# Four residual graph-network layers over 64 graphs, with fast matrix products

A Trainium2 kernel in Tile, and a series of changes to it. Each change is traced through the code, then its result is given.

For each of 64 graphs the kernel loads features and adjacency, then runs four layers, each a normalisation, an aggregation over neighbours and a projection by seven block products added back into `xs`. Python first records every step as an `Op` with an engine, a duration and the ops it depends on, found from the keys that it reads and writes. `Plan.place` simulates the engines, starts an op when its dependencies and buffers allow, and gives each `Buffered` tile a numbered slot that is free again once all ops naming the tile are placed. `emit` then issues the ops sorted by planned start, and each slot is a tag of its own with `bufs=1` in the `sb` or `ps` pool. The weight blocks that the products use and their block sums stay in `const`; matmul results pass through eight `ps` slots.

## The inputs

The reference program's inputs, by name, type and shape:

~~~text
x: float32 [64, 256, 512]
adj: float32 [64, 256, 256]
L0_gnn_W: float32 [512, 512]
L0_gnn_a: float32 [1024, 1]
L1_gnn_kernel: float32 [512, 512]
L1_gnn_bias: float32 [512]
L2_gnn_kernel: float32 [512, 512]
L3_gnn_W: float32 [512, 1024]
~~~

## The kernel

This version passes the check below.

~~~python
import math
from contextlib import ExitStack
import concourse.bass as bass
import concourse.tile as tile
from concourse import mybir
from concourse._compat import with_exitstack
from concourse.masks import make_identity
F32 = mybir.dt.float32
AF = mybir.ActivationFunctionType
ALU = mybir.AluOpType
AX = mybir.AxisListType
P = 128
EPS_LN = 1e-5
EPS_DEG = 1e-6
ALPHA = 0.2
NEG_INF = -9000000000000000.0
HOP = 0.25
APART = 12.0
SPARE = 0.3
A11, A12, A22, S1, S2, S4, S3 = range(7)
B11, B21, B22, T1, T2, T3, T4N = range(7)
class Op:
    def __init__(self, eng, us, fn, tiles, due, urgent):
        self.eng, self.us, self.fn, self.tiles = eng, us, fn, tiles
        self.due, self.urgent = due, urgent
        self.deps, self.heirs = set(), set()
class Plan:
    def __init__(self):
        self.ops, self.writer, self.readers = [], {}, {}
    def add(self, eng, us, fn, reads, writes, tiles, due, urgent):
        op = Op(eng, us, fn, tiles, due, urgent)
        for k in reads:
            op.deps |= self.writer.get(k, set())
        for k in writes:
            op.deps |= self.writer.get(k, set()) | self.readers.get(k, set())
        for k in reads:
            self.readers.setdefault(k, set()).add(op)
        for k in writes:
            self.writer[k] = {op}
            self.readers[k] = set()
        self.ops.append(op)
        return op
    def place(self, buffers):
        for i, op in enumerate(self.ops):
            op.at, op.waits, op.ready = i, len(op.deps), 0.0
            for d in op.deps:
                d.heirs.add(op)
            for t in op.tiles:
                t.uses += 1
        for op in reversed(self.ops):
            for h in op.heirs:
                op.due = min(op.due, h.due - (HOP if h.eng != op.eng else 0.0))
            op.due -= op.us
        free = {op.eng: 0.0 for op in self.ops}
        waiting = {e: [op for op in self.ops if op.eng == e and not op.waits] for e in free}
        slots = {tag: [0.0] * n for tag, n in buffers.items()}
        def buffers_for(op):
            at, got = 0.0, {}
            for t in op.tiles:
                for t in [t] + t.partners:
                    if t.slot is None and t not in got:
                        held = [k for u, k in got.items() if u.tag == t.tag]
                        best = min(
                            (s, k) for k, s in enumerate(slots[t.tag] + [math.inf])
                            if k not in held
                        )
                        if best[0] == math.inf:
                            return None
                        at, got[t] = max(at, best[0] + HOP), best[1]
            return (at if got else 0.0), got
        for _ in self.ops:
            choice = None
            for eng, ops in waiting.items():
                here = None
                for op in ops:
                    got = buffers_for(op)
                    if got is None:
                        continue
                    ready = max(op.ready, got[0])
                    spare = SPARE if eng == "PE" else 0.0
                    rank = (max(free[eng], ready + spare), not op.urgent, op.due, op.at)
                    if here is None or rank < here[0]:
                        here = (rank, max(free[eng], ready), op, got[1])
                if here and (choice is None or (here[1], here[0]) < (choice[1], choice[0])):
                    choice = here
            assert choice, "no instruction can start"
            _, start, op, got = choice
            waiting[op.eng].remove(op)
            op.start, end = start, start + op.us
            free[op.eng] = start + op.us / 3 if op.eng == "DMA" else end
            for t, k in got.items():
                t.slot = k
                slots[t.tag][k] = math.inf
            for t in op.tiles:
                t.uses -= 1
                t.last = max(t.last, end)
                if not t.uses:
                    slots[t.tag][t.slot] = t.last
            for h in op.heirs:
                h.waits -= 1
                h.ready = max(h.ready, end + (HOP if h.eng != op.eng else 0.0))
                if not h.waits:
                    waiting[h.eng].append(h)
    def emit(self):
        for op in sorted(self.ops, key=lambda op: (op.start, op.at)):
            op.fn()
class Buffered:
    def __init__(self, shape, tag, name):
        self.shape, self.tag, self.name = shape, tag, name
        self.uses, self.slot, self.last, self.tile, self.partners = 0, None, 0.0, None, []
@with_exitstack
def kernel_body(
    ctx: ExitStack,
    tc: tile.TileContext,
    x: bass.AP,
    adj: bass.AP,
    w0: bass.AP,
    a0: bass.AP,
    w1: bass.AP,
    b1: bass.AP,
    w2: bass.AP,
    w3: bass.AP,
    out: bass.AP,
):
    nc = tc.nc
    B, N, F = x.shape
    O = w0.shape[1]
    NC = N // P
    FC = F // P
    FH = FC // 2
    OH = O // 2
    PSUM = bass.MemoryType.PSUM
    assert NC == 2
    const = ctx.enter_context(tc.tile_pool(name="const", bufs=1))
    sb = ctx.enter_context(tc.tile_pool(name="sb", bufs=1))
    ps = ctx.enter_context(tc.tile_pool(name="ps", bufs=1, space=PSUM))
    plan = Plan()
    class Tiles:
        def __init__(self, name, due):
            self.name, self.due, self.tiles = name, due, {}
        def declare(self, name, shape, pool=None, tag=None):
            tag = pool or tag or name
            self.tiles[name] = Buffered(shape, tag, f"{name}_{self.name}")
        def together(self, first, second):
            self.tiles[first].partners.append(self.tiles[second])
        def __getitem__(self, name):
            t = self.tiles[name]
            if t.tile is None:
                t.tile = (ps if t.tag == "ps" else sb).tile(
                    t.shape, F32, tag=f"{t.tag}{t.slot}", bufs=1, name=t.name
                )
            return t.tile
        def op(self, eng, us, fn, reads=(), writes=(), urgent=False):
            if eng == "DMA":
                us = 2.0 + us / 150.0
            named = [k.split(".")[0] for k in list(reads) + list(writes)]
            tiles = [self.tiles[n] for n in dict.fromkeys(named) if n in self.tiles]
            mine = lambda ks: [k if k[0] == "=" else (self.name, k) for k in ks]
            plan.add(eng, us, lambda: fn(self), mine(reads), mine(writes), tiles, self.due, urgent)
    ident = const.tile([P, P], F32, name="ident")
    eye = const.tile([P, NC, N], F32, name="eye")
    minus_half = const.tile([P, NC], F32, name="minus_half")
    bias = const.tile([P, O], F32, name="bias")
    wa = const.tile([P, 2, F], F32, name="wa")
    wb = [const.tile([P, 7, FH, OH], F32, name=f"wb{n}") for n in range(5)]
    def spread(to, col):
        nc.tensor.transpose(to, col.to_broadcast([P, P]), ident)
    def constants():
        op = Tiles("c", 0.0).op
        op("POOL", 0.6, lambda g: make_identity(nc, ident), (), ["=ident"])
        op("POOL", 0.1, lambda g: nc.gpsimd.memset(minus_half, -0.5), (), ["=half"])
        def put_eye(g):
            nc.gpsimd.memset(eye, 0.0)
            for c in range(NC):
                nc.gpsimd.tensor_copy(eye[:, c, c * P : (c + 1) * P], ident)
        op("POOL", 1.1, put_eye, ["=ident"], ["=eye"])
        op("DMA", 256, lambda g: nc.sync.dma_start(
            bias, b1.rearrange("(u o) -> u o", u=1).to_broadcast([P, O])), (), ["=bias"])
    def logit_weights():
        me = Tiles("l", 0.0)
        op, declare = me.op, me.declare
        declare("wa_col", [P, 2, FC])
        for k in range(FC):
            declare(f"w0{k}", [P, O], tag="junk")
            op("DMA", 256, lambda g, k=k: nc.sync.dma_start(
                g[f"w0{k}"], w0[k * P : (k + 1) * P, :]), (), [f"w0{k}"])
        for j in range(2):
            declare(f"a{j}", [P, O], tag="off")
            op("DMA", 256, lambda g, j=j: nc.sync.dma_start(
                g[f"a{j}"],
                a0[j * O : (j + 1) * O, :].rearrange("o u -> u o").to_broadcast([P, O])),
               (), [f"a{j}"])
        for k in range(FC):
            for j in range(2):
                declare(f"junk{j}{k}", [P, O], tag="junk")
                op("DVE", 0.77, lambda g, j=j, k=k: nc.vector.scalar_tensor_tensor(
                    g[f"junk{j}{k}"], g[f"w0{k}"], 1.0, g[f"a{j}"], ALU.mult, ALU.mult,
                    accum_out=g["wa_col"][:, j, k : k + 1]),
                   [f"w0{k}", f"a{j}"], [f"junk{j}{k}", f"wa_col.{j}"])
        for j in range(2):
            declare(f"pw{j}", [P, F], "ps")
            def go(g, j=j):
                for k in range(FC):
                    spread(g[f"pw{j}"][:, k * P : (k + 1) * P], g["wa_col"][:, j, k : k + 1])
            op("PE", 0.6, go, [f"wa_col.{j}", "=ident"], [f"pw{j}"])
            op("ACT", 0.59, lambda g, j=j: nc.scalar.copy(wa[:, j, :], g[f"pw{j}"]),
               [f"pw{j}"], [f"=wa{j}"])
    def weight_sums(op, n, b12):
        w = wb[n]
        key = lambda i: b12 if i is None else f"=wb{n}.{i}"
        part = lambda g, i: g[b12] if i is None else w[:, i]
        for to, i, j in ((T1, None, B11), (T2, B22, T1), (T3, B22, None), (T4N, B21, T2)):
            op("POOL", 1.28, lambda g, to=to, i=i, j=j: nc.gpsimd.tensor_tensor(
                w[:, to], part(g, i), part(g, j), ALU.subtract),
               [key(i), key(j)], [key(to)])
    def weight(n, w):
        me = Tiles(f"w{n}", 0.0)
        me.declare("b12", [P, FH, OH], tag="b12")
        for at, i, j in ((B11, 0, 0), (None, 0, 1), (B22, 1, 1), (B21, 1, 0)):
            block = w[i * FH * P : (i + 1) * FH * P, j * OH : (j + 1) * OH].rearrange(
                "(k p) o -> p k o", p=P
            )
            me.op("DMA", 256, lambda g, at=at, block=block: nc.sync.dma_start(
                g["b12"] if at is None else wb[n][:, at], block),
                  (), ["b12" if at is None else f"=wb{n}.{at}"])
        weight_sums(me.op, n, "b12")
    def last_weight():
        me = Tiles("w3", 0.0)
        op, declare = me.op, me.declare
        for n in range(2):
            declare(f"b12_{n}", [P, FH, OH], tag="b12")
        for c in range(O // P):
            j, o = divmod(c * P, OH)
            declare(f"w3n{c}", [P, 2 * F], tag="h")
            op("DMA", 512, lambda g, c=c: nc.sync.dma_start(
                g[f"w3n{c}"], w3[c * P : (c + 1) * P, :]), (), [f"w3n{c}"])
            for n in range(2):
                for i in range(NC):
                    pw = f"pw{c}{n}{i}"
                    declare(pw, [P, FH, P], "ps")
                    def go(g, c=c, n=n, i=i, pw=pw):
                        for k in range(FH):
                            f0 = n * F + (i * FH + k) * P
                            nc.tensor.transpose(
                                g[pw][:, k], g[f"w3n{c}"][:, f0 : f0 + P], ident
                            )
                    op("PE", 0.23, go, [f"w3n{c}", "=ident"], [pw])
                    at = (B21 if i else B11) if j == 0 else (B22 if i else None)
                    key = f"b12_{n}" if at is None else f"=wb{3 + n}.{at}"
                    op("ACT", 0.38, lambda g, n=n, at=at, o=o, pw=pw: nc.scalar.copy(
                        (g[f"b12_{n}"] if at is None else wb[3 + n][:, at])[:, :, o : o + P],
                        g[pw]), [pw], [key])
        for n in range(2):
            weight_sums(op, 3 + n, f"b12_{n}")
    def quarter(t, i, j):
        return t[:, i, j * OH : (j + 1) * OH]
    def graph(b):
        me = Tiles(str(b), APART * b)
        op, declare, together = me.op, me.declare, me.together
        XS = ["xs.00", "xs.01", "xs.10", "xs.11"]
        declare("xs", [P, NC, F])
        declare("a_nat", [P, NC, N])
        op("DMA", 512, lambda g: nc.sync.dma_start(
            g["xs"], x[b].rearrange("(c p) f -> p c f", p=P)), (), XS)
        op("DMA", 256, lambda g: nc.sync.dma_start(
            g["a_nat"], adj[b].rearrange("(c p) m -> p c m", p=P)), (), ["a_nat"])
        def norm(l, scale=None):
            st, mv, rs, nb, h = (f"{n}{l}" for n in ("stats", "mv", "rstd", "nb", "h"))
            declare(st, [P, NC, 6], tag="stats")
            declare(mv, [P, NC, 2], tag="mv")
            declare(rs, [P, NC], tag="rstd")
            declare(nb, [P, NC], tag="nb")
            declare(h, [P, NC, F], tag="h")
            for c in range(NC):
                op("DVE", 0.69, lambda g, c=c: nc.vector.bn_stats(g[st][:, c, :], g["xs"][:, c, :]),
                   XS[2 * c : 2 * c + 2], [f"{st}.{c}"])
                op("DVE", 0.18, lambda g, c=c: nc.vector.bn_aggr(g[mv][:, c, :], g[st][:, c, :]),
                   [f"{st}.{c}"], [f"{mv}.{c}"])
            op("POOL", 0.31, lambda g: nc.gpsimd.tensor_scalar_add(g[rs], g[mv][:, :, 1], EPS_LN),
               [f"{mv}.0", f"{mv}.1"], [rs])
            op("POOL", 0.72, lambda g: nc.gpsimd.tensor_tensor(g[rs], g[rs], minus_half, ALU.pow),
               [rs, "=half"], [rs])
            if scale is not None:
                op("DVE", 0.2, lambda g: nc.vector.tensor_tensor(g[rs], g[rs], g[scale], ALU.mult),
                   [rs, scale], [rs])
            op("DVE", 0.3, lambda g: nc.vector.scalar_tensor_tensor(
                g[nb], g[mv][:, :, 0], -1.0, g[rs], ALU.mult, ALU.mult),
               [f"{mv}.0", f"{mv}.1", rs], [nb])
            for c in range(NC):
                op("ACT", 0.81, lambda g, c=c: nc.scalar.activation(
                    g[h][:, c, :], g["xs"][:, c, :], AF.Relu, bias=g[nb][:, c : c + 1],
                    scale=g[rs][:, c : c + 1]), XS[2 * c : 2 * c + 2] + [nb, rs], [f"{h}.{c}"])
        def left_sums(lo, hi, xw, tag):
            declare(xw, [P, 7, FH, P], tag=tag)
            put = lambda *n: [f"{xw}.{i}" for i in n]
            op("ACT", 0.59, lambda g: nc.scalar.copy(
                g[xw][:, A12 : A22 + 1].rearrange("p h k n -> p k h n"),
                g[hi].rearrange("p k (h n) -> p k h n", h=NC)), [hi], put(A12, A22), urgent=True)
            op("ACT", 0.38, lambda g: nc.scalar.copy(g[xw][:, A11], g[lo][:, :, :P]),
               [lo], put(A11), urgent=True)
            op("DVE", 0.43, lambda g: nc.vector.tensor_tensor(
                g[xw][:, S1], g[lo][:, :, P:], g[xw][:, A22], ALU.add),
               [lo] + put(A22), put(S1), urgent=True)
            op("DVE", 0.43, lambda g: nc.vector.tensor_tensor(
                g[xw][:, S2], g[xw][:, S1], g[xw][:, A11], ALU.subtract),
               put(S1, A11), put(S2), urgent=True)
            for i, o in ((A22, S3), (A12, S4)):
                op("POOL", 0.85, lambda g, i=i, o=o: nc.gpsimd.tensor_tensor(
                    g[xw][:, o], g[xw][:, i], g[xw][:, S2], ALU.subtract),
                   put(i, S2), put(o), urgent=True)
        def aggregate(h, moving, l):
            for half in range(2):
                pt = f"pt{l}_{half}"
                declare(pt, [P, FH, N], "ps")
                def go(g, half=half, pt=pt):
                    for kk in range(FH):
                        k = half * FH + kk
                        for c in range(NC):
                            nc.tensor.matmul(
                                g[pt][:, kk, :],
                                lhsT=g[h][:, c, k * P : (k + 1) * P],
                                rhs=g[moving][:, c, :],
                                start=(c == 0),
                                stop=(c == NC - 1),
                            )
                op("PE", 1.73, go, [f"{h}.0", f"{h}.1", moving], [pt])
            together(f"pt{l}_0", f"pt{l}_1")
            left_sums(f"pt{l}_0", f"pt{l}_1", f"xw{l}", "xw")
        PLACE = {(0, 0): 0, (0, 1): 1, (1, 1): 2}
        def project(operands, l, keep, keep_us, total, last):
            kept = f"c{l}"
            declare(kept, [P, 3, OH], tag="c")
            for t in "zyv":
                declare(f"p{t}{l}", [P, OH], "ps")
            def product(bank, left, right, start):
                t = f"p{bank}{l}"
                ends = len(operands) * FH - 1
                def go(g):
                    for i, (xw, n_w) in enumerate(operands):
                        for k in range(FH):
                            at = i * FH + k
                            nc.tensor.matmul(
                                g[t],
                                lhsT=g[xw][:, left, k],
                                rhs=wb[n_w][:, right, k],
                                start=start and at == 0,
                                stop=at == ends,
                                skip_group_check=True,
                            )
                op("PE", 0.864 * len(operands), go,
                   [f"{xw}.{left}" for xw, _ in operands] + [f"=wb{n_w}.{right}" for _, n_w in operands]
                   + ([] if start else [t]), [t])
            def snap(bank, i, j):
                eng, fn = keep(i, j)
                at = PLACE[i, j]
                op(eng, keep_us, lambda g: fn(g, g[kept][:, at], g[f"p{bank}{l}"]),
                   [f"p{bank}{l}", "=bias"], [f"{kept}.{i}{j}"], urgent=True)
            def add(bank, i, j):
                at = PLACE[i, j]
                op("DVE", total[0], lambda g: total[1](g, i, g[kept][:, at], g[f"p{bank}{l}"]),
                   [f"p{bank}{l}", f"{kept}.{i}{j}"], [f"{kept}.{i}{j}"], urgent=True)
            product("z", A11, B11, True)
            snap("z", 0, 0)
            product("v", S1, T1, True)
            product("z", S2, T2, False)
            snap("z", 0, 1)
            product("y", A12, B21, True)
            add("y", 0, 0)
            product("z", S3, T3, False)
            snap("z", 1, 1)
            add("v", 1, 1)
            product("z", A22, T4N, False)
            last(f"pz{l}")
            product("v", S4, B22, False)
            add("v", 0, 1)
        def plain_keep(i, j):
            return "ACT", lambda g, to, block: nc.scalar.copy(to, block)
        plain_total = (0.43, lambda g, i, to, block: nc.vector.tensor_tensor(to, block, to, ALU.add))
        def both(t):
            return t[:, 0:2].rearrange("p a o -> p (a o)")
        def pieces(l):
            kept = f"c{l}"
            return (
                (1, "xs.10", lambda g: g[f"pz{l}"], [f"pz{l}"], lambda g: quarter(g["xs"], 1, 0), ["xs.10"], 256),
                (1, "xs.11", lambda g: g[kept][:, 2], [f"{kept}.11"], lambda g: quarter(g["xs"], 1, 1), ["xs.11"], 256),
                (0, "xs.0", lambda g: both(g[kept]), [f"{kept}.00", f"{kept}.01"], lambda g: g["xs"][:, 0, :], ["xs.00", "xs.01"], 512),
            )
        declare("pa", [P, NC, N], "ps")
        def transpose_a(g):
            for m in range(NC):
                for c in range(NC):
                    nc.tensor.transpose(
                        g["pa"][:, m, c * P : (c + 1) * P],
                        g["a_nat"][:, c, m * P : (m + 1) * P], ident
                    )
        op("PE", 0.45, transpose_a, ["a_nat", "=ident"], ["pa"])
        declare("aT", [P, NC, N])
        op("ACT", 0.59, lambda g: nc.scalar.copy(g["aT"], g["pa"]), ["pa"], ["aT"], urgent=True)
        declare("deg", [P, NC])
        declare("dh", [P, NC])
        declare("rdeg", [P, NC])
        norm(0)
        op("DVE", 0.67, lambda g: nc.vector.tensor_reduce(g["deg"], g["a_nat"], AX.X, ALU.add),
           ["a_nat"], ["deg"])
        op("POOL", 0.36, lambda g: nc.gpsimd.tensor_scalar_add(g["dh"], g["deg"], 1.0), ["deg"], ["dh"])
        op("POOL", 0.72, lambda g: nc.gpsimd.tensor_tensor(g["dh"], g["dh"], minus_half, ALU.pow),
           ["dh", "=half"], ["dh"])
        op("DVE", 0.18, lambda g: nc.vector.tensor_scalar_max(g["rdeg"], g["deg"], EPS_DEG),
           ["deg"], ["rdeg"])
        op("DVE", 0.18, lambda g: nc.vector.reciprocal(g["rdeg"], g["rdeg"]), ["rdeg"], ["rdeg"])
        declare("lg", [P, 2, NC])
        for j in range(2):
            for c in range(NC):
                declare(f"junk{j}{c}", [P, F], tag="junk")
                op("DVE", 0.77, lambda g, j=j, c=c: nc.vector.scalar_tensor_tensor(
                    g[f"junk{j}{c}"], g["h0"][:, c, :], 1.0, wa[:, j, :], ALU.mult, ALU.mult,
                    accum_out=g["lg"][:, j, c : c + 1]),
                   [f"h0.{c}", f"=wa{j}"], [f"junk{j}{c}", f"lg.{j}{c}"])
        declare("pl", [P, N], "ps")
        def spread_logits(g):
            for c in range(NC):
                spread(g["pl"][:, c * P : (c + 1) * P], g["lg"][:, 0, c : c + 1])
        op("PE", 0.23, spread_logits, ["lg.00", "lg.01", "=ident"], ["pl"])
        declare("e", [P, NC, N], tag="mva")
        for c in range(NC):
            op("ACT", 0.47, lambda g, c=c: nc.scalar.activation(
                g["e"][:, c, :], g["pl"], AF.Identity, bias=g["lg"][:, 1, c : c + 1]),
               ["pl", f"lg.1{c}"], [f"e.{c}"], urgent=True)
        E = ["e.0", "e.1"]
        declare("off", [P, NC, N])
        op("DVE", 0.48, lambda g: nc.vector.tensor_scalar(
            g["off"], g["aT"], 0.5, NEG_INF, ALU.is_le, ALU.mult), ["aT"], ["off"])
        op("DVE", 0.69, lambda g: nc.vector.scalar_tensor_tensor(
            g["e"], g["e"], ALPHA, g["e"], ALU.mult, ALU.max), E, E)
        op("DVE", 0.69, lambda g: nc.vector.scalar_tensor_tensor(
            g["e"], g["aT"], 0.5, g["e"], ALU.is_gt, ALU.mult), E + ["aT"], E)
        op("DVE", 0.69, lambda g: nc.vector.tensor_tensor(g["e"], g["e"], g["off"], ALU.add),
           E + ["off"], E)
        declare("top", [P, NC])
        op("DVE", 0.68, lambda g: nc.vector.tensor_reduce(g["top"], g["e"], AX.X, ALU.max, negate=True),
           E, ["top"])
        declare("den", [P, NC])
        for c in range(NC):
            op("ACT", 0.69, lambda g, c=c: nc.scalar.activation(
                g["e"][:, c, :], g["e"][:, c, :], AF.Exp, bias=g["top"][:, c : c + 1],
                accum_out=g["den"][:, c : c + 1]), [f"e.{c}", "top"], [f"e.{c}", f"den.{c}"])
        op("DVE", 0.17, lambda g: nc.vector.reciprocal(g["den"], g["den"]),
           ["den.0", "den.1"], ["den.0", "den.1"])
        for c in range(NC):
            op("DVE", 0.37, lambda g, c=c: nc.vector.tensor_scalar_mul(
                g["e"][:, c, :], g["e"][:, c, :], g["den"][:, c : c + 1]),
               [f"e.{c}", f"den.{c}"], [f"e.{c}", "e"])
        aggregate("h0", "e", 0)
        def elu0(i, key, y, y_keys, to, to_keys, n, tag):
            us = 0.42 if n == 256 else 0.61
            ex = f"ex{tag}"
            declare(ex, [P, n], tag=f"ex{n}")
            op("ACT", us, lambda g: nc.scalar.activation(g[ex], y(g), AF.Relu, scale=-1.0),
               y_keys, [ex], urgent="pz0" in y_keys)
            op("ACT", us, lambda g: nc.scalar.activation(g[ex], g[ex], AF.Exp, scale=-1.0), [ex], [ex])
            us = 0.43 if n == 256 else 0.69
            op("DVE", us, lambda g: nc.vector.scalar_tensor_tensor(
                to(g), y(g), 0.0, to(g), ALU.max, ALU.add), y_keys + to_keys, to_keys,
               urgent="pz0" in y_keys)
            op("DVE", us, lambda g: nc.vector.scalar_tensor_tensor(
                to(g), g[ex], -1.0, to(g), ALU.add, ALU.add), [ex] + to_keys, to_keys)
        first, second, third = pieces(0)
        project([("xw0", 0)], 0, plain_keep, 0.38, plain_total, lambda _: elu0(*first, "a"))
        elu0(*second, "b")
        elu0(*third, "c")
        norm(1, "dh")
        declare("ahT", [P, NC, N], tag="mva")
        op("POOL", 1.28, lambda g: nc.gpsimd.tensor_tensor(g["ahT"], g["aT"], eye, ALU.add),
           ["aT", "=eye"], ["ahT"])
        aggregate("h1", "ahT", 1)
        def scaled(g, i, to, block, j):
            nc.vector.scalar_tensor_tensor(
                to, block, g["dh"][:, i : i + 1], bias[:, j * OH : (j + 1) * OH], ALU.mult, ALU.add
            )
        def scaled_keep(i, j):
            return "DVE", lambda g, to, block: scaled(g, i, to, block, j)
        scaled_total = (0.49, lambda g, i, to, block: nc.vector.scalar_tensor_tensor(
            to, block, g["dh"][:, i : i + 1], to, ALU.mult, ALU.add))
        def relu_add(i, key, y, y_keys, to, to_keys, n):
            op("DVE", 0.43 if n == 256 else 0.69, lambda g: nc.vector.scalar_tensor_tensor(
                to(g), y(g), 0.0, to(g), ALU.max, ALU.add), y_keys + to_keys, to_keys,
               urgent="pz3" in y_keys)
        first, second, third = pieces(1)
        def last1(pz):
            declare("v1", [P, OH], tag="ex256")
            op("DVE", 0.49, lambda g: scaled(g, 1, g["v1"], g[pz], 0), [pz, "=bias"], ["v1"], urgent=True)
            relu_add(1, "xs.10", lambda g: g["v1"], ["v1"], first[4], first[5], 256)
        project([("xw1", 1)], 1, scaled_keep, 0.49, scaled_total, last1)
        relu_add(*second)
        relu_add(*third)
        norm(2)
        declare("mask", [P, NC])
        for c in range(NC):
            declare(f"junkm{c}", [P, F], tag="junk")
            op("ACT", 0.91, lambda g, c=c: nc.scalar.activation(
                g[f"junkm{c}"], g["xs"][:, c, :], AF.Abs, bias=g["xs"][:, c, 0:1], scale=-1.0,
                accum_out=g["mask"][:, c : c + 1]),
               XS[2 * c : 2 * c + 2], [f"junkm{c}", f"mask.{c}"])
        op("DVE", 0.17, lambda g: nc.vector.tensor_scalar(g["mask"], g["mask"], 0.0, None, ALU.is_gt),
           ["mask.0", "mask.1"], ["mask.0", "mask.1"])
        aggregate("h2", "aT", 2)
        def masked(i, key, y, y_keys, to, to_keys, n, tag):
            v = f"v2{tag}"
            declare(v, [P, n], tag=f"ex{n}")
            op("ACT", 0.5 if n == 256 else 0.72, lambda g: nc.scalar.activation(
                g[v], y(g), AF.Relu, scale=g["mask"][:, i : i + 1]), y_keys + [f"mask.{i}"], [v],
               urgent="pz2" in y_keys)
            op("DVE", 0.43 if n == 256 else 0.69, lambda g: nc.vector.tensor_tensor(
                to(g), g[v], to(g), ALU.add), [v] + to_keys, to_keys)
        first, second, third = pieces(2)
        project([("xw2", 2)], 2, plain_keep, 0.38, plain_total, lambda _: masked(*first, "a"))
        masked(*second, "b")
        masked(*third, "c")
        norm(3)
        declare("pr", [P, N], "ps")
        def spread_rdeg(g):
            for c in range(NC):
                spread(g["pr"][:, c * P : (c + 1) * P], g["rdeg"][:, c : c + 1])
        op("PE", 0.23, spread_rdeg, ["rdeg", "mv3.0", "=ident"], ["pr"])
        for c in range(NC):
            op("DVE", 0.43, lambda g, c=c: nc.vector.tensor_tensor(
                g["aT"][:, c, :], g["aT"][:, c, :], g["pr"], ALU.mult), ["pr", "aT"],
               ["aT", f"aT3.{c}"], urgent=True)
        for half in range(2):
            ph = f"ph_{half}"
            declare(ph, [P, FH, N], "ps")
            def transpose_h(g, half=half, ph=ph):
                for kk in range(FH):
                    k = half * FH + kk
                    for c in range(NC):
                        nc.tensor.transpose(
                            g[ph][:, kk, c * P : (c + 1) * P],
                            g["h3"][:, c, k * P : (k + 1) * P], ident
                        )
            op("PE", 0.45, transpose_h, ["h3.0", "h3.1", "=ident"], [ph])
        together("ph_0", "ph_1")
        left_sums("ph_0", "ph_1", "hw", "hw")
        aggregate("h3", "aT", 3)
        project([("hw", 3), ("xw3", 4)], 3, plain_keep, 0.38, plain_total,
                lambda _: relu_add(*pieces(3)[0]))
        _, second, third = pieces(3)
        relu_add(*second)
        relu_add(*third)
        op("DMA", 512, lambda g: nc.sync.dma_start(
            out[b].rearrange("(c p) f -> p c f", p=P), g["xs"]), XS, [])
    constants()
    logit_weights()
    weight(0, w0)
    weight(1, w1)
    weight(2, w2)
    last_weight()
    for b in range(B):
        graph(b)
    buffers = dict(
        xs=5, a_nat=2, aT=5, h=5, mva=4, xw=4, hw=1, c=3, off=2, junk=4, b12=1, ex256=3, ex512=2,
        wa_col=1, ps=8,
    )
    for tag in ("stats", "mv", "rstd", "nb", "deg", "dh", "rdeg", "lg", "top", "den", "mask"):
        buffers[tag] = 6
    plan.place(buffers)
    with tc.manual_schedule():
        plan.emit()
_INS = [
    "x", "adj", "L0_gnn_W", "L0_gnn_a", "L1_gnn_kernel", "L1_gnn_bias",
    "L2_gnn_kernel", "L3_gnn_W",
]
_OUTS = [((64, 256, 512), "float32")]
def kernel(**inputs):
    import numpy as _np
    import concourse.bacc as _bacc
    import concourse.tile as _tile
    from concourse import mybir as _mybir
    from concourse.bass_utils import run_bass_kernel_spmd as _run
    nc = _bacc.Bacc("TRN2", target_bir_lowering=False, num_devices=1)
    arrays, args = {}, []
    for name in _INS:
        a = _np.ascontiguousarray(inputs[name])
        arrays[f"in_{name}_dram"] = a
        args.append(nc.dram_tensor(f"in_{name}_dram", a.shape, _mybir.dt.from_np(a.dtype), kind="ExternalInput").ap())
    for i, (shape, dtype) in enumerate(_OUTS):
        dt = _mybir.dt.from_np(_np.dtype(dtype))
        args.append(nc.dram_tensor(f"out_{i}_dram", shape, dt, kind="ExternalOutput").ap())
    with _tile.TileContext(nc) as tc:
        kernel_body(tc, *args)
    r = _run(nc, [arrays], core_ids=[0])
    got = tuple(r.results[0][f"out_{i}_dram"] for i in range(len(_OUTS)))
    return got[0]
~~~

## The check

Each version is built for the chip and then run in the instruction-level simulator with its race detector on. The run must end, and the outputs must be finite and agree with the reference within bounds. A version can fail by a data race (a PSUM bank conflict among them), a semaphore race, a deadlock, NaN or inf, wrong values, a read of memory that it has not written, or a refusal by the build. The simulator fills memory that was never written with NaN and refuses most reads of bytes that still belong to an earlier tile. Tile gives a tile its slot at its first write; tiles of one tag take their slots in the order in which the code first writes them, while other ready work may be reordered; a deadlock over slots is found when the kernel is built.

## Change 1, to the kernel above

This one passes the check and is taken as given; a later change starts from it.

~~~diff
--- before.py
+++ after.py
@@ -10,12 +10,14 @@
 ALU = mybir.AluOpType
 AX = mybir.AxisListType
 P = 128
+BANK = 512
 EPS_LN = 1e-5
 EPS_DEG = 1e-6
 ALPHA = 0.2
 NEG_INF = -9000000000000000.0
 HOP = 0.25
-APART = 12.0
+APART = 14.0
+STRETCH = 1.15
 SPARE = 0.3
 A11, A12, A22, S1, S2, S4, S3 = range(7)
 B11, B21, B22, T1, T2, T3, T4N = range(7)
@@ -28,6 +30,8 @@
     def __init__(self):
         self.ops, self.writer, self.readers = [], {}, {}
     def add(self, eng, us, fn, reads, writes, tiles, due, urgent):
+        if eng not in ("PE", "DMA"):
+            us *= STRETCH
         op = Op(eng, us, fn, tiles, due, urgent)
         for k in reads:
             op.deps |= self.writer.get(k, set())
@@ -145,10 +149,14 @@
             self.tiles[first].partners.append(self.tiles[second])
         def __getitem__(self, name):
             t = self.tiles[name]
-            if t.tile is None:
-                t.tile = (ps if t.tag == "ps" else sb).tile(
-                    t.shape, F32, tag=f"{t.tag}{t.slot}", bufs=1, name=t.name
-                )
+            assert t in self.open, f"{name} is not among the keys"
+            if t.tile is None and t.tag == "ps":
+                bank = ps.tile([P, BANK], F32, tag=f"ps{t.slot}", bufs=1, name=t.name)
+                t.tile = bank[:, : math.prod(t.shape[1:])]
+                if len(t.shape) == 3:
+                    t.tile = t.tile.rearrange("p (a b) -> p a b", a=t.shape[1])
+            elif t.tile is None:
+                t.tile = sb.tile(t.shape, F32, tag=f"{t.tag}{t.slot}", bufs=1, name=t.name)
             return t.tile
         def op(self, eng, us, fn, reads=(), writes=(), urgent=False):
             if eng == "DMA":
@@ -156,7 +164,10 @@
             named = [k.split(".")[0] for k in list(reads) + list(writes)]
             tiles = [self.tiles[n] for n in dict.fromkeys(named) if n in self.tiles]
             mine = lambda ks: [k if k[0] == "=" else (self.name, k) for k in ks]
-            plan.add(eng, us, lambda: fn(self), mine(reads), mine(writes), tiles, self.due, urgent)
+            def go():
+                self.open = tiles
+                fn(self)
+            plan.add(eng, us, go, mine(reads), mine(writes), tiles, self.due, urgent)
     ident = const.tile([P, P], F32, name="ident")
     eye = const.tile([P, NC, N], F32, name="eye")
     minus_half = const.tile([P, NC], F32, name="minus_half")
@@ -327,7 +338,7 @@
             together(f"pt{l}_0", f"pt{l}_1")
             left_sums(f"pt{l}_0", f"pt{l}_1", f"xw{l}", "xw")
         PLACE = {(0, 0): 0, (0, 1): 1, (1, 1): 2}
-        def project(operands, l, keep, keep_us, total, last):
+        def project(operands, l, keep, keep_us, total, last, also=[]):
             kept = f"c{l}"
             declare(kept, [P, 3, OH], tag="c")
             for t in "zyv":
@@ -354,11 +365,11 @@
                 eng, fn = keep(i, j)
                 at = PLACE[i, j]
                 op(eng, keep_us, lambda g: fn(g, g[kept][:, at], g[f"p{bank}{l}"]),
-                   [f"p{bank}{l}", "=bias"], [f"{kept}.{i}{j}"], urgent=True)
+                   [f"p{bank}{l}"] + also, [f"{kept}.{i}{j}"], urgent=True)
             def add(bank, i, j):
                 at = PLACE[i, j]
                 op("DVE", total[0], lambda g: total[1](g, i, g[kept][:, at], g[f"p{bank}{l}"]),
-                   [f"p{bank}{l}", f"{kept}.{i}{j}"], [f"{kept}.{i}{j}"], urgent=True)
+                   [f"p{bank}{l}", f"{kept}.{i}{j}"] + also, [f"{kept}.{i}{j}"], urgent=True)
             product("z", A11, B11, True)
             snap("z", 0, 0)
             product("v", S1, T1, True)
@@ -488,9 +499,9 @@
         first, second, third = pieces(1)
         def last1(pz):
             declare("v1", [P, OH], tag="ex256")
-            op("DVE", 0.49, lambda g: scaled(g, 1, g["v1"], g[pz], 0), [pz, "=bias"], ["v1"], urgent=True)
+            op("DVE", 0.49, lambda g: scaled(g, 1, g["v1"], g[pz], 0), [pz, "dh", "=bias"], ["v1"], urgent=True)
             relu_add(1, "xs.10", lambda g: g["v1"], ["v1"], first[4], first[5], 256)
-        project([("xw1", 1)], 1, scaled_keep, 0.49, scaled_total, last1)
+        project([("xw1", 1)], 1, scaled_keep, 0.49, scaled_total, last1, ["dh", "=bias"])
         relu_add(*second)
         relu_add(*third)
         norm(2)
~~~

## Change 2, to the kernel above

~~~diff
--- before.py
+++ after.py
@@ -557,11 +557,12 @@
     for b in range(B):
         graph(b)
     buffers = dict(
-        xs=5, a_nat=2, aT=5, h=5, mva=4, xw=4, hw=1, c=3, off=2, junk=4, b12=1, ex256=3, ex512=2,
+        xs=6, a_nat=2, aT=6, h=5, mva=4, xw=5, hw=2, c=4, off=2, junk=4, b12=2, ex256=3, ex512=2,
         wa_col=1, ps=8,
     )
     for tag in ("stats", "mv", "rstd", "nb", "deg", "dh", "rdeg", "lg", "top", "den", "mask"):
         buffers[tag] = 6
+    buffers.update({'xw': 4, 'hw': 1, 'h': 5, 'aT': 5, 'c': 3, 'xs': 5})
     plan.place(buffers)
     with tc.manual_schedule():
         plan.emit()
~~~

The change raises several counts in `buffers`, then resets six tags with `buffers.update`, so that the net difference is `b12` going from one slot to two. Two things are to be checked: whether all `const` and `sb` tiles, with a second `b12` slot, fit in an SBUF partition, and whether the new plan emits every `dh` read before its slot is rewritten.

`out` is 64 × 256 × 512 and is stored from `xs`, so `F` = `O` = 512, `N` = 256 and `OH` = 256. Per partition, `const` holds 512 (`ident`), 2,048 (`eye`), 32 (`minus_half`, padded), 2,048 (`bias`), 4,096 (`wa`) and 5 × 14,336 (`wb`): 80,416 bytes.

In `sb` every slot is its own tag with `bufs=1`, so slots add up. `min` in `buffers_for` prefers an untouched slot, at 0.0, to a released one, so the five `b12` tiles occupy both slots. Bytes: `xs` 20,480, `h` 20,480, `xw` 28,672, `hw` 7,168, `aT` 10,240, `c` 9,216, `mva` and `junk` 8,192 each, `a_nat`, `off`, `ex512` and `b12` 4,096 each, `ex256` 3,072, small tags 2,336. The sum is 134,432. The Trainium skill's page "SBUF — State Buffer" leaves about 208 KiB; after `const`, about 132,500 bytes remain. `sb` does not fit.

`scaled` still fetches `dh` without a key, but slot waits are settled on leaving `TileContext`, after the pools of `kernel_body` close. The build stops at `sb` first.

Verdict: the build refuses it.

Result: the version was refused by the build.

~~~text
ValueError: Not enough space for pool "sb" with 131.28125 kb per partition, max_allocated=0 in MemoryType.SB. There was 129.3125 kb per partition left
  Pool allocated at kernel.py:135
  line 590, in kernel: kernel_body(tc, *args)
~~~

## Change 3, to the kernel above

~~~diff
--- before.py
+++ after.py
@@ -557,11 +557,12 @@
     for b in range(B):
         graph(b)
     buffers = dict(
-        xs=5, a_nat=2, aT=5, h=5, mva=4, xw=4, hw=1, c=3, off=2, junk=4, b12=1, ex256=3, ex512=2,
+        xs=6, a_nat=2, aT=6, h=5, mva=4, xw=5, hw=2, c=4, off=2, junk=4, b12=2, ex256=3, ex512=2,
         wa_col=1, ps=8,
     )
     for tag in ("stats", "mv", "rstd", "nb", "deg", "dh", "rdeg", "lg", "top", "den", "mask"):
         buffers[tag] = 6
+    buffers.update({'xw': 4, 'hw': 1, 'h': 5, 'aT': 5, 'c': 3, 'xs': 6})
     plan.place(buffers)
     with tc.manual_schedule():
         plan.emit()
~~~

The change raises several counts in `buffers`, then overrides six tags with `buffers.update`, so that the net difference is six `xs` slots instead of five and two `b12` slots instead of one. Two things are to be checked: whether the `const` and `sb` tiles still fit in an SBUF partition, and whether each `dh` tile outlives layer 1's unkeyed reads with six graphs admitted.

With `F` = `O` = 512 and `N` = 256, an `xs` tile `[P, NC, F]` takes 4,096 bytes per partition and a `b12` tile `[P, FH, OH]` takes 2,048. Each slot becomes a separate tag with `bufs=1`, and `buffers_for` takes an untouched slot, at time 0.0, before any released one. There are 64 `xs` tiles and five `b12` tiles, so all six and both two slots are really allocated.

The slots of the kernel above sum to 132,384 bytes in `sb`: 130,048 in the large tags and 2,336 in the padded small ones. One more `xs` and one more `b12` add 6,144, giving 138,528. `const` takes 80,416, of which the five `wb` are 71,680. The Trainium skill's page "SBUF — State Buffer" puts usable space at about 208 KiB, which leaves about 132,500 bytes. `sb` needs about 6,000 more than that.

In layer 1 `scaled` and `scaled_total` fetch `dh` outside their keys, so its slot may be handed on early. That is judged over slots on leaving `TileContext`; the `sb` pool, closed with `kernel_body`, is refused before.

Verdict: the build refuses it.

Result: the version was refused by the build.

~~~text
ValueError: Not enough space for pool "sb" with 135.28125 kb per partition, max_allocated=0 in MemoryType.SB. There was 129.3125 kb per partition left
  Pool allocated at kernel.py:135
  line 590, in kernel: kernel_body(tc, *args)
~~~

## Change 4, on top of change 1

~~~diff
--- before.py
+++ after.py
@@ -499,9 +499,9 @@
         first, second, third = pieces(1)
         def last1(pz):
             declare("v1", [P, OH], tag="ex256")
-            op("DVE", 0.49, lambda g: scaled(g, 1, g["v1"], g[pz], 0), [pz, "dh", "=bias"], ["v1"], urgent=True)
+            op("DVE", 0.49, lambda g: scaled(g, 1, g["v1"], g[pz], 0), [pz, "=bias"], ["v1"], urgent=True)
             relu_add(1, "xs.10", lambda g: g["v1"], ["v1"], first[4], first[5], 256)
-        project([("xw1", 1)], 1, scaled_keep, 0.49, scaled_total, last1, ["dh", "=bias"])
+        project([("xw1", 1)], 1, scaled_keep, 0.49, scaled_total, last1)
         relu_add(*second)
         relu_add(*third)
         norm(2)
~~~

The change takes `dh` out of the keys of `last1` and drops the `also` argument, `dh` and `=bias`, from layer 1's call of `project`. Two things are to be checked: whether the tile `g["dh"]` fetched in `scaled` and `scaled_total` is in `self.open` when those ops run, and whether the load of `bias` is emitted before layer 1's `snap` ops read it.

In the version it starts from, `go` sets `self.open = tiles`, the tiles named by the op's own keys, and `__getitem__` asserts `t in self.open`. Without the last argument `also` is `[]`, so layer 1's `snap` names only `p{bank}{l}` and `c1`. Its function is `scaled_keep`, which calls `scaled` and fetches `g["dh"]`. `dh` is declared in the same graph, so the lookup succeeds and the assertion then tests it against a list that lacks it.

Within a graph `snap("z", 0, 0)` comes first: `add("y", 0, 0)` reads the `c1.00` it writes, and later `z` products must wait for its read of `pz1`. So in any planned order the first op of layer 1's projection to fetch `dh` is a `snap`, and `emit` stops there. The `add` ops and `last1` lack `dh` too.

The `bias` load is a DMA keyed `=bias`, and only `last1` still names that key. No dependency now puts the load ahead of the `snap` ops, a second gap. In `scaled` only `g["dh"]` goes through `__getitem__`, so the build is refused on `dh`.

Verdict: the build refuses it.

Result: the version was refused by the build.

~~~text
AssertionError: dh is not among the keys
  line 367, in <lambda>: op(eng, keep_us, lambda g: fn(g, g[kept][:, at], g[f"p{bank}{l}"]),
  line 492, in <lambda>: return "DVE", lambda g, to, block: scaled(g, i, to, block, j)
  line 489, in scaled: to, block, g["dh"][:, i : i + 1], bias[:, j * OH : (j + 1) * OH], ALU.mult, ALU.add
  line 152, in __getitem__: assert t in self.open, f"{name} is not among the keys"
~~~

## Change 5, to the kernel above

~~~diff
--- before.py
+++ after.py
@@ -15,7 +15,7 @@
 ALPHA = 0.2
 NEG_INF = -9000000000000000.0
 HOP = 0.25
-APART = 12.0
+APART = 10.0
 SPARE = 0.3
 A11, A12, A22, S1, S2, S4, S3 = range(7)
 B11, B21, B22, T1, T2, T3, T4N = range(7)
@@ -557,7 +557,7 @@
     for b in range(B):
         graph(b)
     buffers = dict(
-        xs=5, a_nat=2, aT=5, h=5, mva=4, xw=4, hw=1, c=3, off=2, junk=4, b12=1, ex256=3, ex512=2,
+        xs=6, a_nat=2, aT=6, h=5, mva=4, xw=5, hw=2, c=4, off=2, junk=4, b12=2, ex256=3, ex512=2,
         wa_col=1, ps=8,
     )
     for tag in ("stats", "mv", "rstd", "nb", "deg", "dh", "rdeg", "lg", "top", "den", "mask"):
~~~

The change lowers `APART` from 12 to 10 and adds one slot each to `xs`, `aT`, `xw`, `hw`, `c` and `b12`. Two things are to be checked: whether the enlarged `sb` tiles together with the `const` tiles fit in an SBUF partition, and whether layer 1's unkeyed `dh` reads are emitted before a later graph reuses the slot when graphs start closer together.

`xs` tiles are `[P, NC, F]`, 4,096 bytes per partition with `F` = 512; `aT` is 2,048, `xw` and `hw` are 7 × 2 × 128 × 4 = 7,168 each, `c` is 3,072 and `b12` 2,048. One more of each adds 25,600 bytes. `buffers_for` takes a slot still at 0.0 before any released one, and 64 graphs (five tiles for `b12`) outnumber the slots, so every new slot becomes its own `bufs=1` tag.

The earlier counts sum to 132,384 bytes, so `sb` now needs 157,984. `const` holds 80,416: five `wb` of 14,336, plus `wa`, `eye`, `bias`, `ident` and `minus_half`. By the Trainium skill's page "SBUF — State Buffer" about 208 KiB is usable, so about 132,500 bytes remain for `sb`. The pool is more than 25,000 bytes too large.

`APART` = 10 moves the planned due times, and `dh` is read in `scaled` and `scaled_total` without a key. Both concern the order of emitted ops, which meets the slots only on leaving `TileContext`. The pools of `kernel_body` close before that, and `sb` has no room.

Verdict: the build refuses it.

Result: the version was refused by the build.

~~~text
ValueError: Not enough space for pool "sb" with 154.28125 kb per partition, max_allocated=0 in MemoryType.SB. There was 129.3125 kb per partition left
  Pool allocated at kernel.py:135
  line 589, in kernel: kernel_body(tc, *args)
~~~
